# A change to a kernel

A Trainium2 kernel in raw Bass. Each change is traced through the code before it is run; then its result is given, and at the end why.

## The inputs

From the reference program:

~~~python
kernel_name = 'mk_cond_resid_d2_seqx_r2_a05498'
_drawn_inputs = setup_inputs
def setup_inputs(seed: int=0):
    np.random.seed(seed)
    _w = jnp.asarray
    def _rec_inputs():
        import jax
        import jax.numpy as jnp
        _rk = jax.random.key(seed)
        x = -0.000125 + 0.9999 * jax.random.normal(jax.random.fold_in(_rk, 1), (32, 128, 512), jnp.float32)
        _lenS = 128 - jax.random.randint(jax.random.fold_in(_rk, 7), (32,), 0, max(1, 128 // 4) + 1, jnp.int32)
        _lenS2 = 128 - jax.random.randint(jax.random.fold_in(_rk, 8), (32,), 0, max(1, 128 // 4) + 1, jnp.int32)
        cond_1024 = -0.00493535 + 1.00056 * jax.random.normal(jax.random.fold_in(_rk, 11), (32, 512), jnp.float32)
        return (x, cond_1024)
    x, cond_1024 = _rec_inputs()
    def _L0_cond_setup():
        import jax, jax.numpy as jnp
        import numpy as np
        N, T, D, H = (64, 256, 512, 512)
        key = jax.random.key(seed)
        k1, k2, k3, k4 = jax.random.split(key, 4)
        x = jax.random.normal(k1, (N, T, D), dtype=jnp.float32)
        h0 = jax.random.normal(k2, (N, H), dtype=jnp.float32)
        Wx = jax.random.normal(k3, (D, H), dtype=jnp.float32) / np.sqrt(D)
        Wh = jax.random.normal(k4, (H, H), dtype=jnp.float32) / np.sqrt(H)
        b = jnp.zeros((H,), dtype=jnp.float32)
        return {'x': x, 'h0': h0, 'Wx': Wx, 'Wh': Wh, 'b': b}
    _L0_cond_all = _L0_cond_setup()
    _L0_cond_in = {k: v for k, v in _L0_cond_all.items() if k in ('Wx', 'Wh', 'b')}
    del _L0_cond_all
    def _L1_cond_setup():
        import jax, jax.numpy as jnp
        import numpy as np
        import math
        N, T, D, H = (64, 256, 512, 512)
        key = jax.random.key(seed)
        k1, k2, k3, k4 = jax.random.split(key, 4)
        x = jax.random.normal(k1, (N, T, D), dtype=jnp.float32)
        h0 = jax.random.normal(k2, (N, H), dtype=jnp.float32)
        Wx = jax.random.normal(k3, (D, 4 * H), dtype=jnp.float32) / math.sqrt(D)
        Wh = jax.random.normal(k4, (H, 4 * H), dtype=jnp.float32) / math.sqrt(H)
        b = jnp.zeros((4 * H,), dtype=jnp.float32)
        return {'x': x, 'h0': h0, 'Wx': Wx, 'Wh': Wh, 'b': b}
    _L1_cond_all = _L1_cond_setup()
    _L1_cond_in = {k: v for k, v in _L1_cond_all.items() if k in ('Wx', 'Wh', 'b')}
    del _L1_cond_all
    return {'x': x, 'cond_1024': cond_1024, 'L0_cond_Wx': _L0_cond_in['Wx'], 'L0_cond_Wh': _L0_cond_in['Wh'], 'L0_cond_b': _L0_cond_in['b'], 'L1_cond_Wx': _L1_cond_in['Wx'], 'L1_cond_Wh': _L1_cond_in['Wh'], 'L1_cond_b': _L1_cond_in['b']}
def setup_inputs(seed=0):
    import zlib
    import numpy as np
    out = dict(_drawn_inputs(seed))
    spreads = {'L0_cond_b': (0.0, 0.1), 'L1_cond_b': (0.0, 0.295)}
    factors = {}
    for name, (base, spread) in spreads.items():
        noise = np.random.default_rng([zlib.crc32(name.encode()), seed]).standard_normal(out[name].shape)
        drawn = base * np.exp(spread * noise) if base else spread * noise
        out[name] = jnp.asarray(drawn.astype(out[name].dtype))
    for name, factor in factors.items():
        out[name] = (out[name] * factor).astype(out[name].dtype)
    return out
~~~

## The kernel

This version passes the check below. Parts that the changes do not touch are left out, as marked.

~~~python
from contextlib import ExitStack
import concourse.bass as bass
from concourse import mybir
ALU = mybir.AluOpType
ACT = mybir.ActivationFunctionType
F32 = mybir.dt.float32
F16 = mybir.dt.float16
BF16 = mybir.dt.bfloat16
I32 = mybir.dt.int32
P = 128
TG = 4
DMA = 16
LAG = 7
NX = 8
N0 = 2
S1 = 6
G1 = S1 // TG
# ... lines 18 to 23 stand in the diff
def rnn_lstm_kernel(nc, x, h0, WxR, WhR, bR, WxL, WhL, bL, out):
    B, T, D = x.shape
    H = WhR.shape[0]
    J = H // P
    G = WhL.shape[1] // H
    GH = G * H
    GU = G * P
    NG = T // TG
    assert D == H and B * J == P and TG * B == P and J == TG and GU == 512 and B == 32
    ctx = ExitStack()
    with ctx:
# ... lines 35 to 43 left out
        wxl = [[sb(f"wxl_hi{k}", [P, GH], F16) for k in range(J)], [sb(f"wxl_lo{k}", [P, GH], F16) for k in range(J)]]
        wr_raw = [sb("whr_raw", [P, J * H]), sb("wxr_raw", [P, J * H])]
        wr = [[sb(f"whr_{part}", [P, J * H], F16) for part in ("hi", "lo")], [sb(f"wxr_{part}", [P, J * H], F16) for part in ("hi", "lo")]]
        bias_l = sb("bias_l", [P, GU])
        bias_r_0 = sb("bias_r_and_zeros", [P, 2 * P])
        bias_r = bias_r_0[:, 0:P]
        xb = [sb(f"xb{i}", [P, TG, P]) for i in range(NX)]
        xT = [sb(f"xT{i}", [P, J, TG, B]) for i in range(2)]
# ... lines 52 to 62 left out
        gates = sb("gates", [P, GU])
# ... lines 64 to 90 left out
        g_inverses = sb("g_inverses", [P, 6, NG])
# ... lines 92 to 96 left out
        g_scale, g_scale_r = g_inverses[:, 1:3, :], g_inverses[:, 4:6, :]
        OF_H, OF_X = 0, 1
# ... lines 99 to 107 left out
        yA = [wr_raw[OF_H][:, i * 8 * P:(i + 1) * 8 * P].rearrange("p (a k q b) -> p a k q b", a=8, k=2, q=2) for i in range(2)]
        yS = [[wxl_raw[0][:, (2 * part + i) * 448:(2 * part + i + 1) * 448].bitcast(F16) for i in range(2)] for part in (0, 1)]
        peak_row, peak_largest, peak_wide = wxl_raw[2][0:1, 0:4 * P], wxl_raw[2][0:1, 4 * P:4 * P + 4], wxl_raw[3][:, 0:4]
        HALF = 2 * P
# ... lines 112 to 170 left out
        y_split = sem("y_split")
# ... lines 172 to 176 left out
        y_blocks = sem("y_blocks")
# ... lines 178 to 188 left out
        lstm_mm = sem("lstm_product")
        lstm_if_mm = sem("lstm_product_of_i_and_f")
        lstm_pre = sem("lstm_preactivation")
        l_seeded = sem("lstm_bias_in_place")
        lstm_act = sem("lstm_activation")
        lstm_fc = sem("lstm_products_of_c")
        lstm_c = sem("lstm_c")
        lstm_h = sem("lstm_h")
# ... lines 197 to 202 left out
        stored = sem("out_stored")
        stored_by_act = sem("out_stored_by_scalar")
        END = T + LAG
# ... lines 206 to 211 left out
        BATCHES = [(G1, 3)] + [(g, 4) for g in range(4, NG, 4)]
        BY_PRODUCT = 3
        BATCH_AT = [SCALE_AT[OF_X], 12] + [TG * g - 6 for g, _ in BATCHES[2:BY_PRODUCT]] + [TG * g - 7 for g, _ in BATCHES[BY_PRODUCT:]]
# ... lines 215 to 217 left out
        TURN_X_AT.update({4 * g - 4: g for g in range(3, NG)})
        PEAK_AT = {4 * g - 19: [g] for g in range(8, NG)}
# ... lines 220 to 222 left out
        PEAK_ON_ACT_AT = {3: [1], 7: [2], 8: [3], 9: [4], 10: [5, 6, 7]}
        W_BOUND_AT = {1: [(OF_H, 0)], 2: [(OF_H, 1)], 3: [(OF_H, 2)], 4: [(OF_H, 3)], 6: [(OF_X, 0)], 7: [(OF_X, 1), (OF_X, 2)], 8: [(OF_X, 3)]}
        W_HIGH_AT = {5: [(OF_H, 0)], 6: [(OF_H, 1), (OF_H, 2)], 7: [(OF_H, 3)], 9: [(OF_X, 1), (OF_X, 2)], 10: [(OF_X, 3)]}
        W_HIGH_LATE_AT = {8: [(OF_X, 0)]}
# ... lines 227 to 233 stand in the diff
        Y_HALVES_AT.update({4 * g + 4: g for g in range(G1 + 1, G2)})
        T_ORDER = (1, 3, 2, 4)
        T_MADE_AT = {14 + i: range(3 * i, min(32, 3 * i + 3)) for i in range(11)}
        T_HIGH_AT = {k: [(T_ORDER[i // 2], i % 2)] for i, k in enumerate((17, 18, 19, 21, 22, 23, 24, 25))}
        T_LOW_AT = T_HIGH_AT
        TURN_FIRST = range(R0, S2 + LAG - 1)
# ... lines 240 to 244 left out
            return EXCHANGE[OF_X] + i
        def group_scales(eng, g):
            eng.wait_ge(scale_step, X_STEPS * (batch_of(g) + 1))
        def y_turned(g):
# ... lines 249 to 255 stand in the diff
        def gates_psum(s, half):
            if s < S3:
                return ps_l[s % 4][:, half * HALF:(half + 1) * HALF]
            return ps_l[(s - S2) // 2 % 2 * 2 + half][:, s % 2 * HALF:(s % 2 + 1) * HALF]
        def y_splits(s):
            return s // TG - G1 + 1 if s < S2 else G2 - G1 + (s - S2) // 2 + 1
# ... lines 262 to 265 left out
            dst, src = [v[:, rows:2 * rows].rearrange("p (k m n) -> p k m n", k=J // 2, m=2) for v in (halves, whole)]
            return [(halves[:, 0:rows], whole[:, 0:rows])] + [(dst[:, :, 1 - m, :], src[:, :, m, :]) for m in (0, 1)]
        def first_in_halves(g):
            return max(0, S1 - TG * g)
        def in_halves(v, g):
# ... lines 271 to 280 stand in the diff
        raw = [whl_raw, wxl_raw]
        split = [whl, wxl]
        def wait(eng, s, value):
            if value > 0:
                eng.wait_ge(s, value)
# ... lines 286 to 292 stand in the diff
        def unscale_l(s):
            g, _ = group(s)
            return 1.0 if s < N0 else m_unscale[:, :] if s < S1 else unscale[:, g:g + 1]
        def sliced_dram(t, first):
            v = t.rearrange("b t (j u) -> j b t u", j=J)
            return [v[j, :, first:first + TG, :] for j in range(J)]
# ... lines 299 to 302 left out
        def quarter(j):
            return slice(j * B, (j + 1) * B)
        def input_product_done(eng, s):
            if s == 0:
                eng.wait_ge(lstm_mm, 1)
            elif s > 0:
# ... lines 309 to 317 stand in the diff
                eng.dma_start(xb[g % NX][quarter(j), :, :], src).then_inc(x_in[g % NX], DMA)
        @block.sync
        def _(sp):
            def load_chunk(dst, w, k, loaded, behind):
                sp.wait_ge(behind, DMA)
                sp.dma_start(dst, chunk_rows(w, k)).then_inc(loaded, DMA)
            load_x(sp, 0)
            sp.dma_start(wr_raw[OF_X][:, :], WxR.rearrange("(p k) n -> p (k n)", k=J)).then_inc(s_wr[OF_X], DMA)
            sp.dma_start(wr_raw[OF_H][:, :], WhR.rearrange("(p k) n -> p (k n)", k=J)).then_inc(s_wr[OF_H], DMA)
            load_chunk(whl_raw[0][:, :], WhL, 0, s_whl[0], s_wr[OF_X])
            load_chunk(whl_raw[1][:, :], WhL, 1, s_whl[1], s_wr[OF_H])
            load_x(sp, 1)
# ... lines 330 to 335 left out
            load_x(sp, 2)
            sp.wait_ge(s_wxl[2], DMA)
            load_x(sp, 3)
            for g in range(4, NX):
                load_x(sp, g)
            def peaks_to_row(i):
                first, count = BATCHES[i]
                sp.wait_ge(x_peaked, first + count - G1)
                if i == BY_PRODUCT:
                    sp.wait_ge(t_split, 8)
                wait(sp, row_reduced, i - BY_PRODUCT)
                sp.dma_start(peak_row,
                             peaks[:, X_PEAK + first:X_PEAK + first + count]).then_inc(row_loaded, DMA)
            def peaks_to_all(i):
                n = i - BY_PRODUCT
                sp.wait_ge(row_reduced, n + 1)
                wait(sp, scale_step, X_STEPS * (i - 1) + 1 if n > 0 else 0)
                sp.dma_start(peak_wide, peak_largest.unsqueeze(1).broadcast_to([1, P, 4])).then_inc(wide_loaded, DMA)
            for g in range(NG - 1):
# ... lines 355 to 357 left out
                sp.wait_ge(out_done, TG * (g + 1))
                for j, dst in enumerate(sliced_dram(out, g * TG)):
                    sp.dma_start(dst, xb[g % NX][quarter(j), :, :]).then_inc(stored, DMA)
                if g + NX < NG:
                    sp.wait_ge(stored, DMA * J * (g + 1))
                    load_x(sp, g + NX)
            sp.wait_ge(out_done, T - 1)
# ... lines 365 to 374 stand in the diff
            pool.wait_ge(ident_zero, 1)
            nc.gpsimd.affine_select(out=ident[:, :], in_=ident[:, :], compare_op=ALU.not_equal, fill=1.0, base=0,
                                    pattern=[[-1, P]], channel_multiplier=1).then_inc(ident_done, 1)
            nc.gpsimd.memset(ones[:, :], 1.0).then_inc(ones_done, 1)
            nc.gpsimd.memset(bias_r_0[:, P:2 * P], 0.0).then_inc(bias_r_zeros, 1)
            def add_out(s):
                g, t = group(s)
                pool.wait_ge(lstm_h, s + 1)
                if N0 <= s + 1 < T:
                    pool.wait_ge(lstm_lo, s + 2 - N0)
                nc.gpsimd.tensor_tensor(xb[g % NX][:, t, :], xb[g % NX][:, t, :], h_l[s % 2][:, :], ALU.add).then_inc(out_done, 1)
            def add_y(r):
                g, t = group(r)
# ... lines 388 to 392 left out
                nc.gpsimd.tensor_tensor(xb[g % NX][:, t, :], xb[g % NX][:, t, :], h_r[r % 2][:, :], ALU.add).then_inc(y_done, 1)
# ... lines 394 to 396 left out
            def t_piece(i):
                n, chunk, cols = T_ORDER[i // 8], i % 8 // 4, i % 4 * HALF
# ... lines 399 to 409 left out
                nc.gpsimd.tensor_tensor(dst, a, b, ALU.subtract).then_inc(t_made, 1)
            def constants():
                pool.wait_ge(t_split, 4)
                nc.gpsimd.memset(zeros, 0.0).then_inc(const_done, 1)
                nc.gpsimd.tensor_tensor(bias_diff, bias_l[:, 0:HALF], bias_l[:, HALF:GU], ALU.subtract).then_inc(const_done, 1)
            def y_block(s, out, a, b, op):
                y = yA[s // TG % 2][:, :, :, s % TG // 2, :]
                nc.gpsimd.tensor_tensor(y[:, out, :, :], y[:, a, :, :], y[:, b, :, :], op).then_inc(y_blocks, 1)
            def y_in_blocks(s):
                done = 4 * ((s - S2) // 2)
# ... lines 420 to 422 left out
                pool.wait_ge(y_blocks, done + 1)
                y_block(s, 5, 4, 2, ALU.subtract)
                pool.wait_ge(y_blocks, done + 3)
# ... lines 426 to 432 left out
            def add_yT(r):
                g, t = group(r)
                if g >= G2:
                    if t == 0:
# ... lines 437 to 440 left out
                        else:
                            pool.wait_ge(y_split, y_splits(4 * (g - 1) - 1))
                    first = 0 if t % 2 else 2
                    pool.wait_ge(rnn_hT, r + 2)
                    nc.gpsimd.tensor_tensor(yA[g % 2][:, first:first + 2, :, t // 2, :],
# ... lines 446 to 448 left out
                if t == 0:
                    pool.wait_ge(x_turned, g + 1)
                    if g == 2:
                        pool.wait_ge(lstm_mm, N0)
                        pool.wait_ge(w_split[OF_H], 1)
                    if g == 3:
                        input_product_done(pool, TG - 1)
                    if g == 4:
                        input_product_done(pool, S1 - 1)
                        pool.wait_ge(y_split, 1)
                    if g >= 5:
                        pool.wait_ge(y_split, g - 1 - G1)
                pool.wait_ge(rnn_hT, r + 2)
                nc.gpsimd.tensor_tensor(y_turned(g)[:, :, t, :], xT[g % 2][:, :, t, :], hT_r[:, :, :], ALU.add).then_inc(yT_done, 1)
            for k in range(END):
                if 0 <= k - LAG < T - 1:
                    add_out(k - LAG)
                if R0 <= k < RS:
                    add_bias_r16(k)
                for i in T_MADE_AT.get(k, []):
                    t_piece(i)
                if k == CONST_AT:
# ... lines 471 to 477 stand in the diff
                    add_y(k)
        @block.scalar
        def _(act):
            act.dma_start(h0n[:, :], h0.rearrange("b (j u) -> j b u", j=J)).then_inc(s_h0, DMA)
            act.dma_start(bias_rows_r, bR.rearrange("(j u) -> j u", j=J)).then_inc(s_bias_r, DMA)
            act.dma_start(bias_rows_l.rearrange("j (g u) -> j g u", g=G),
                          bL.rearrange("(g j u) -> j g u", g=G, j=J)).then_inc(s_bias_l, DMA)
            act.wait_ge(ones_done, 1)
            nc.scalar.activation(table_first[:, :], ones[:, 0:1], ACT.Sigmoid)
            act.wait_ge(bias_mm, 1)
            nc.scalar.activation(bias_r, ps_l[2][:, 0:P], ACT.Copy).then_inc(bias_done, 1)
            def bias_of_l():
                act.wait_ge(bias_mm, 2)
                nc.scalar.activation(bias_l[:, :], ps_l[1][:, :], ACT.Copy).then_inc(bias_done, 1)
            def seed_step_0():
                act.wait_ge(bias_done, 2)
                act.wait_ge(banks_written, 1)
                nc.scalar.activation(ps_l[0][:, :], bias_l[:, :], ACT.Copy).then_inc(l0_seeded, 1)
            def x16_hi(g):
                act.wait_ge(x_turned, g + 1)
                group_scales(act, g)
                if g - 2 >= RG:
                    act.wait_ge(x_mm, TG * (g - 1))
                nc.scalar.activation(x16[0][g % 2][:, :, :], xT[g % 2][:, :, :, :].rearrange("p k t b -> p k (t b)"), ACT.Copy,
                                     scale=g_scale_r[:, OF_X, g:g + 1]).then_inc(x16_high, 1)
            def y_scale(g):
                first, end = N0 if g == 0 else 0, min(TG, S1 - TG * g)
                act.wait_ge(yT_done, TG * g + end)
                act.wait_ge(m_step, 2)
                y = y_turned(g)[:, :, first:end, :]
                nc.scalar.activation(y, y, ACT.Copy, scale=m_scale[:, :]).then_inc(y_scaled, 1)
            def y_hi(g):
                act.wait_ge(yT_done, TG * (g + 1))
                group_scales(act, g)
                if g == G1:
                    act.wait_ge(lstm_mm, N0)
                    act.wait_ge(w_split[OF_H], J)
                if g - 2 >= G1:
                    input_product_done(act, TG * (g - 1) - 1)
                nc.scalar.activation(in_halves(y16[0][g % 2], g), in_f32(g), ACT.Copy,
                                     scale=g_scale[:, OF_X, g:g + 1]).then_inc(y_high, 1)
# ... lines 519 to 529 stand in the diff
                act.wait_ge(y_split, y_splits(TG * 2))
                if n == 4:
                    act.wait_ge(r_split, 6)
                    act.wait_ge(x_mm, R0)
                nc.scalar.activation(tw[n][0][:, chunk, :], t_block(n, chunk), ACT.Copy,
                                     scale=w_scale[:, OF_X:OF_X + 1]).then_inc(t_high, 1)
            def zero_first(p):
                s = pair_step(p)
                act.wait_ge(const_done, 2)
                sums_taken(act, s - 3)
                nc.scalar.activation(gates_psum(s, 0), zeros, ACT.Copy).then_inc(a_zeroed, 1)
            def bias_second(p):
                s = pair_step(p)
                sums_taken(act, s - 3)
                g, _ = group(s)
                nc.scalar.activation(gates_psum(s + 1, 1), bias_l[:, HALF:GU], ACT.Copy,
                                     scale=g_inverses[:, 0, g:g + 1]).then_inc(b_biased, 1)
            def copy_m1(p):
                s = pair_step(p)
                act.wait_ge(m1_mm, p + 1)
                nc.scalar.activation(gates_psum(s, 1), gates_psum(s, 0), ACT.Copy).then_inc(m1_copied, 1)
            def copy_m7(p):
                s = pair_step(p)
                act.wait_ge(m5_mm, p + 1)
                nc.scalar.activation(gates_psum(s + 1, 0), gates_psum(s + 1, 1), ACT.Copy).then_inc(m7_copied, 1)
            def take_u2(p):
                s = pair_step(p)
                g, _ = group(s)
                act.wait_ge(m6_mm, p + 1)
                wait(act, in_21_done, p)
                nc.scalar.activation(u2, gates_psum(s, 1), ACT.Copy, scale=unscale[:, g:g + 1]).then_inc(u2_out, 1)
            def take_u4(p):
                s = pair_step(p)
                g, _ = group(s)
                act.wait_ge(m5_mm, p + 1)
                sums_taken(act, s - 3)
                nc.scalar.activation(in_22[p % 2], gates_psum(s, 1), ACT.Copy, scale=unscale[:, g:g + 1]).then_inc(u4_out, 1)
            def weight_bound(of, k):
                act.wait_ge((s_whl, s_wxl)[of][k], DMA)
                nc.scalar.activation(split[of][1][k][:, :].bitcast(BF16), raw[of][k][:, :], ACT.Abs,
                                     accum_out=peaks[:, J * of + k:J * of + k + 1]).then_inc(w_peaked[of], 1)
            def peak_by_act(g):
# ... lines 572 to 574 left out
                else:
                    act.wait_ge(w_split[OF_H], J)
                    act.wait_ge(lstm_mm, N0)
# ... lines 578 to 580 left out
            def rnn_weight_bound():
                act.wait_ge(s_wr[OF_H], DMA)
                nc.scalar.activation(wr[OF_H][1][:, :].bitcast(BF16), wr_raw[OF_H][:, :], ACT.Abs,
                                     accum_out=peaks[:, R_PEAK + OF_H:R_PEAK + OF_H + 1]).then_inc(r_peaked, 1)
            def weight_high(of, k):
                act.wait_ge(w_step[of], W_STEPS)
                nc.scalar.activation(split[of][0][k][:, :], raw[of][k][:, :], ACT.Copy,
                                     scale=w_scale[:, of:of + 1]).then_inc(w_high[of], 1)
            def rnn_weight_high(of):
                act.wait_ge(r_step, R_STEPS)
                for dst, src in r_parts(wr[of][0], wr_raw[of]):
                    nc.scalar.activation(dst, src, ACT.Copy, scale=r_scale[:, of:of + 1]).then_inc(r_high[of], 1)
            def other_half_out(r):
# ... lines 594 to 597 left out
                nc.scalar.activation(xr[r % 2][64:128, :], ps_r[r % 2][0:64, P:2 * P], ACT.Copy,
                                     scale=unscale_r[0:64, g:g + 1]).then_inc(r16_out, 1)
            def seed_f32(r):
# ... lines 601 to 603 left out
                nc.scalar.activation(ps_r[r % 2][:, 0:P], bias_r, ACT.Copy).then_inc(r_seeded, 1)
            def seed_r(r):
# ... lines 606 to 610 left out
                nc.scalar.activation(ps_r[r % 2][:, 0:2 * P], bias_r_0[:, :], ACT.Copy,
                                     scale=g_inverses[:, 3, g:g + 1]).then_inc(r_seeded, 1)
            def rnn_h_hi(r):
                g = (r + 1) // TG
# ... lines 615 to 617 left out
                nc.scalar.activation(hT_r_hi[:, :, :], hT_r[:, :, :], ACT.Copy, scale=g_scale_r[:, OF_H, g:g + 1]).then_inc(rnn_hi, 1)
            def seed_l(s):
                g, _ = group(s)
                if s == N0:
                    act.wait_ge(bias_done, 2)
                    act.wait_ge(m_step, 2)
                sums_taken(act, s - 4)
                if s >= S1:
                    group_scales(act, g)
                nc.scalar.activation(ps_l[s % 4][:, :], bias_l[:, :], ACT.Copy,
                                     scale=m_scale[:, :] if s < S1 else g_inverses[:, 0, g:g + 1]).then_inc(l_seeded, 1)
            def gates_from_psum(s):
                act.wait_ge(lstm_mm, s + 1)
                wait(act, lstm_h, s)
                sums = ps_l[s % 4]
                nc.scalar.activation(gates[:, 0:2 * P], sums[:, 0:2 * P], ACT.Sigmoid, scale=unscale_l(s)).then_inc(lstm_act, 1)
                nc.scalar.activation(gates[:, 3 * P:GU], sums[:, 3 * P:GU], ACT.Tanh, scale=unscale_l(s)).then_inc(lstm_act, 1)
                nc.scalar.activation(gates[:, 2 * P:3 * P], sums[:, 2 * P:3 * P], ACT.Sigmoid, scale=unscale_l(s)).then_inc(lstm_act, 1)
            def gate_values(s):
                act.wait_ge(lstm_pre, 2 * (s - S2) + 1)
                nc.scalar.activation(gates[:, 0:2 * P], pre_l[:, 0:2 * P], ACT.Sigmoid).then_inc(lstm_act, 1)
# ... lines 639 to 644 stand in the diff
            def rnn_tanh(r):
                if r < R0:
                    act.wait_ge(rnn_mm, r + 1)
                else:
                    act.wait_ge(rnn_pre, r + 1 - R0)
                wait(act, y_done, r - 1)
                nc.scalar.activation(h_r[r % 2][:, :], ps_r[r % 2][:, 0:P] if r < R0 else pre_r[:, :], ACT.Tanh).then_inc(rnn_h, 1)
            for k in range(END):
                n, t = k // TG, k % TG
# ... lines 654 to 659 stand in the diff
                        zero_first(pair_at(k))
                    if pair_at(k - 1) is not None and k - LAG + 2 < S3:
                        take_u2(pair_at(k - 1))
# ... lines 663 to 668 stand in the diff
                        seed_l(k - LAG + 2)
                    for n_t, chunk in T_HIGH_AT.get(k, []):
                        t_block_high(n_t, chunk)
                    for of, chunk in W_HIGH_AT.get(k, []):
# ... lines 673 to 679 left out
                if S2 <= k - 3 < T and k % 2:
                    y_pair_hi(k - 3)
                if R0 <= k < T:
# ... lines 683 to 685 left out
                if k < T:
# ... lines 687 to 701 left out
                if RS <= k + 2 < T:
                    seed_r(k + 2)
                if R0 - 1 <= k < T - 1:
# ... lines 705 to 707 left out
                if k == LAG - 1:
                    seed_l(N0)
# ... lines 710 to 714 left out
                    for of, chunk in W_HIGH_AT.get(k, []):
                        weight_high(of, chunk)
                    for of, chunk in W_BOUND_AT.get(k, []):
                        weight_bound(of, chunk)
# ... lines 719 to 726 stand in the diff
            dve.wait_ge(ident_done, 1)
            nc.vector.tensor_copy(spread_j.rearrange("p (j b) -> p j b", j=J),
                                  ident[0:J, 0:J].unsqueeze(2).broadcast_to([J, J, B])).then_inc(spread_j_done, 1)
            def start_state():
                dve.wait_ge(s_h0, DMA)
                nc.vector.transpose(hT_r[:, :, :], by_chunk(h0n[:, :])).then_inc(rnn_hT, 1)
                nc.vector.transpose(h0T[:, :].rearrange("p (k b) -> p k b", k=J), by_chunk(h0n[:, :])).then_inc(h0_turned, 1)
            def turn_x(g):
                x_loaded(dve, g)
                if g >= 2:
                    dve.wait_ge(yT_done, TG * (g - 1))
                    if g - 2 <= RG:
                        dve.wait_ge(x_mm, min(R0, TG * (g - 1)))
                    if g - 2 >= RG:
                        dve.wait_ge(x16_split, g - 1 - RG)
                nc.vector.transpose(xT[g % 2][:, :, :, :].rearrange("p k t b -> p t k b"),
                                    xb[g % NX][:, :, :].rearrange("p t (l k) -> p t k l", k=J)).then_inc(x_turned, 1)
            def x16_lo(g):
                dve.wait_ge(x16_high, g - RG + 1)
                nc.vector.scalar_tensor_tensor(out=x16[1][g % 2][:, :, :],
                                               in0=xT[g % 2][:, :, :, :].rearrange("p k t b -> p k (t b)"),
                                               scalar=g_scale_r[:, OF_X, g:g + 1], in1=x16[0][g % 2][:, :, :],
                                               op0=ALU.mult, op1=ALU.subtract).then_inc(x16_split, 1)
            def peak_of_x(g):
                x_loaded(dve, g)
                if g == 8:
                    dve.wait_ge(x_peaked, g - G1)
                nc.vector.tensor_reduce(peaks[:, X_PEAK + g:X_PEAK + g + 1], xb[g % NX][:, :, :].rearrange("p t u -> p (t u)"),
                                        mybir.AxisListType.X, ALU.max, apply_absolute_value=True).then_inc(x_peaked, 1)
# ... lines 756 to 763 stand in the diff
                                               scalar=g_scale[:, OF_X, g:g + 1], in1=in_halves(y16[0][g % 2], g),
                                               op0=ALU.mult, op1=ALU.subtract).then_inc(y_split, 1)
            def spread(exchange, n):
                dve.wait_ge(peaks_T, exchange + 1)
# ... lines 768 to 771 left out
                nc.vector.tensor_scalar(peak_diag[0:n, 0:n], ident[0:n, 0:n], peak_col[0:n, :], None, ALU.mult).then_inc(peaks_diag, 1)
            def unit_and_products(first, inverse_h, inverse_x, scale, least, done, steps):
                unit = factors[:, first:first + 1]
                nc.vector.tensor_scalar(unit, inverse_h, inverse_x, least, ALU.max, ALU.mult).then_inc(done, 1)
                dve.wait_ge(done, steps + 1)
                nc.vector.tensor_scalar(factors[:, first + 1:first + 3], scale[:, :], unit, None, ALU.mult).then_inc(done, 1)
            def weight_scale(of):
                col, done = slice(of, of + 1), w_step[of]
# ... lines 780 to 785 left out
                nc.vector.tensor_reduce(w_peak[:, col], bounds, mybir.AxisListType.X, ALU.max).then_inc(done, 1)
                dve.wait_ge(done, 1)
                nc.vector.tensor_scalar(w_peak[:, col], w_peak[:, col], 2.0 ** -60, None, ALU.max).then_inc(done, 1)
                dve.wait_ge(done, 2)
                nc.vector.tensor_scalar(w_power[:, col].bitcast(I32), w_peak[:, col].bitcast(I32), 0x7F800000, None,
                                        ALU.bitwise_and).then_inc(done, 1)
                dve.wait_ge(done, 3)
                nc.vector.tensor_scalar(w_inverse[:, col], w_power[:, col], 2.0 ** -12, None, ALU.mult).then_inc(done, 1)
                dve.wait_ge(done, 4)
                nc.vector.reciprocal(w_scale[:, col], w_inverse[:, col]).then_inc(done, 1)
                dve.wait_ge(done, 5)
                if of == OF_H:
                    nc.vector.tensor_scalar(m_unscale[:, :], w_inverse[:, 0:1], 2.0 ** -14, None, ALU.mult).then_inc(m_step, 1)
                    dve.wait_ge(m_step, 1)
                    nc.vector.reciprocal(m_scale[:, :], m_unscale[:, :]).then_inc(m_step, 1)
            def lstm_unit():
                done = w_step[OF_X]
                dve.wait_ge(peaks_all, EXCHANGE[OF_X] + 1)
                nc.vector.tensor_reduce(wxl_bound[:, 0:1], ps_pk[:, P:P + J], mybir.AxisListType.X, ALU.max).then_inc(done, 1)
                dve.wait_ge(done, W_STEPS + 1)
                nc.vector.tensor_scalar(wxl_bound[:, 1:2], wxl_bound[:, 0:1], 2.0 ** -60, 2.0 ** -12, ALU.max, ALU.mult).then_inc(done, 1)
                dve.wait_ge(done, W_STEPS + 2)
                nc.vector.tensor_scalar(wxl_bound[:, 2:3].bitcast(I32), wxl_bound[:, 1:2].bitcast(I32), 0x7F800000, None,
                                        ALU.bitwise_and).then_inc(done, 1)
                dve.wait_ge(done, W_STEPS + 3)
# ... lines 811 to 824 left out
            def x_power(i):
# ... lines 826 to 835 left out
                dve.wait_ge(done, X_STEPS * i + 1)
                nc.vector.tensor_scalar(g_power[:, cols].bitcast(I32), g_bound[:, cols].bitcast(I32), 0x7F800000, None,
                                        ALU.bitwise_and).then_inc(done, 1)
            def reduce_row(i):
                n = i - BY_PRODUCT
                dve.wait_ge(row_loaded, DMA * (n + 1))
                wait(dve, wide_loaded, DMA * n)
                nc.vector.tensor_reduce(peak_largest, peak_row.rearrange("o (p c) -> o c p", c=4), mybir.AxisListType.X,
                                        ALU.max).then_inc(row_reduced, 1)
            def x_products(i):
# ... lines 846 to 851 left out
                nc.vector.tensor_tensor(g_products[:, :, cols], g_power[:, cols].unsqueeze(1).broadcast_to(shape),
                                        factors[:, :].unsqueeze(2).broadcast_to(shape), ALU.mult).then_inc(scale_step, 1)
            def x_inverses(i):
# ... lines 855 to 857 left out
                nc.vector.reciprocal(g_inverses[:, :, cols], g_products[:, :, cols]).then_inc(scale_step, 1)
            def rnn_weight_peak():
                dve.wait_ge(s_wr[OF_X], DMA)
                nc.vector.tensor_reduce(peaks[:, R_PEAK + OF_X:R_PEAK + OF_X + 1], wr_raw[OF_X][:, :], mybir.AxisListType.X, ALU.max,
                                        apply_absolute_value=True).then_inc(r_peaked, 1)
            def rnn_weight_low(of):
                dve.wait_ge(r_high[of], 3)
                for (dst, src), (high, _) in zip(r_parts(wr[of][1], wr_raw[of]), r_parts(wr[of][0], wr_raw[of])):
                    nc.vector.scalar_tensor_tensor(out=dst, in0=src, scalar=r_scale[:, of:of + 1],
                                                   in1=high, op0=ALU.mult, op1=ALU.subtract).then_inc(r_split, 1)
            def weight_low(of, k):
                dve.wait_ge(w_high[of], k + 1)
                nc.vector.scalar_tensor_tensor(out=split[of][1][k][:, :], in0=raw[of][k][:, :], scalar=w_scale[:, of:of + 1],
                                               in1=split[of][0][k][:, :], op0=ALU.mult, op1=ALU.subtract).then_inc(w_split[of], 1)
            def t_block_low(n, chunk):
                dve.wait_ge(t_high, 2 * T_ORDER.index(n) + chunk + 1)
                nc.vector.scalar_tensor_tensor(out=tw[n][1][:, chunk, :], in0=t_block(n, chunk), scalar=w_scale[:, OF_X:OF_X + 1],
                                               in1=tw[n][0][:, chunk, :], op0=ALU.mult, op1=ALU.subtract).then_inc(t_split, 1)
            def sums_with_bias(s):
                if s < S3:
                    dve.wait_ge(lstm_mm, s + 1)
                else:
                    dve.wait_ge(lstm_if_mm, s - S3 + 1)
                added = [bias_l[:, 0:HALF], bias_l[:, HALF:GU]]
                if s % 2:
                    p = (s - S2) // 2
                    added = [in_21[p % 2], in_22[p % 2]]
                    dve.wait_ge(in_21_done, p + 1)
                    dve.wait_ge(u4_out, p + 1)
                for half in (0, 1):
                    if half == 1 and s >= S3:
                        dve.wait_ge(lstm_mm, s + 1)
                    nc.vector.scalar_tensor_tensor(out=pre_l[:, half * HALF:(half + 1) * HALF], in0=gates_psum(s, half),
# ... lines 891 to 897 stand in the diff
                    dve.wait_ge(c_zero, 1)
                wait(dve, lstm_c, s)
                nc.vector.tensor_tensor(fc[:, :], gates[:, P:2 * P], c[:, :], ALU.mult).then_inc(lstm_fc, 1)
                dve.wait_ge(lstm_act, 4 * s + 2)
                nc.vector.tensor_tensor(ig[:, :], gates[:, 0:P], gates[:, 3 * P:GU], ALU.mult).then_inc(lstm_fc, 1)
                dve.wait_ge(lstm_fc, 2 * s + 2)
                nc.vector.tensor_tensor(c[:, :], fc[:, :], ig[:, :], ALU.add).then_inc(lstm_c, 1)
            def hidden(s):
                n, m = s + 1, s + 2 - N0
                dve.wait_ge(lstm_act, 4 * s + 4)
                if N0 <= n < T:
                    factor = 2.0 ** 14 if n < S1 else g_scale[:, OF_H, n // TG:n // TG + 1]
# ... lines 910 to 912 left out
                    nc.vector.scalar_tensor_tensor(out=h_hi[:, :], in0=gates[:, 2 * P:3 * P], scalar=factor, in1=tanh_c[:, :],
                                                   op0=ALU.mult, op1=ALU.mult).then_inc(lstm_hi, 1)
                    dve.wait_ge(lstm_hi, m)
                    dve.wait_ge(lstm_mm, n)
                    nc.vector.transpose(hT_hi[:, :, :], by_chunk(h_hi[:, :])).then_inc(lstm_hT_hi, 1)
                wait(dve, out_done, s - 1)
                if n == T:
                    dve.wait_ge(y_done, T)
                nc.vector.tensor_tensor(h_l[s % 2][:, :], gates[:, 2 * P:3 * P], tanh_c[:, :], ALU.mult).then_inc(lstm_h, 1)
                if n < N0:
                    dve.wait_ge(lstm_h, n)
                    nc.vector.transpose(hT_l[:, :, :], by_chunk(h_l[s % 2][:, :])).then_inc(lstm_hT, 1)
                elif n == T:
                    g, t = group(s)
                    dve.wait_ge(lstm_h, n)
                    dve.wait_ge(out_done, s)
                    nc.vector.tensor_tensor(xb[g % NX][:, t, :], xb[g % NX][:, t, :], h_l[s % 2][:, :], ALU.add).then_inc(out_done, 1)
                else:
                    dve.wait_ge(lstm_h, n)
                    wait(dve, lstm_hT_lo, m - 1)
                    nc.vector.scalar_tensor_tensor(out=h_lo[:, :], in0=h_l[s % 2][:, :], scalar=factor, in1=h_hi[:, :],
                                                   op0=ALU.mult, op1=ALU.subtract).then_inc(lstm_lo, 1)
                    dve.wait_ge(lstm_lo, m)
                    nc.vector.transpose(hT_lo[:, :, :], by_chunk(h_lo[:, :])).then_inc(lstm_hT_lo, 1)
            def rnn_add_r16(r):
# ... lines 938 to 942 left out
                nc.vector.scalar_tensor_tensor(out=pre_r[:, :], in0=ps_r[r % 2][:, 0:P], scalar=unscale_r[:, g:g + 1],
                                               in1=xr[r % 2][:, :], op0=ALU.mult, op1=ALU.add).then_inc(rnn_pre, 1)
            def rnn_h_lo(r):
                g, n = (r + 1) // TG, r + 2 - R0
                dve.wait_ge(rnn_hi, n)
                nc.vector.scalar_tensor_tensor(out=hT_r_lo[:, :, :].rearrange("p k b -> p (k b)"),
# ... lines 949 to 951 left out
                                               op0=ALU.mult, op1=ALU.subtract).then_inc(rnn_lo, 1)
# ... lines 953 to 1029 left out
        def _(pe):
            def gate_slice(w, j):
                return w[:, :].rearrange("p (g j u) -> p j g u", j=J, u=P)[:, j, :, :]
# ... lines 1033 to 1056 left out
            def recurrent_l(s):
                if s < N0:
# ... lines 1059 to 1063 left out
                    last.then_inc(lstm_mm, 1)
# ... lines 1065 to 1077 left out
                last.then_inc(lstm_mm, 1)
            def recurrent_halves(s):
                m = s + 1 - N0
                def parts_of(half, *parts):
                    for h_part, w_part in parts:
                        for k in range(J):
                            for j in range(J):
                                last = nc.tensor.matmul(gates_psum(s, half)[quarter(j), :], (hT_hi, hT_lo)[h_part][:, k, :],
                                                        gate_slice(whl[w_part][k], j)[:, 2 * half:2 * half + 2, :], start=False,
                                                        stop=(h_part == 1 and k == J - 1), skip_group_check=True)
# ... lines 1088 to 1092 left out
                parts_of(0, (1, 0)).then_inc(lstm_if_mm, 1)
                parts_of(1, (1, 0)).then_inc(lstm_mm, 1)
            def product_l(s):
                g, t = group(s)
                pe.wait_ge(l_seeded, s - N0 + 1)
                if s < S1:
                    if s == N0 or t == 0:
                        pe.wait_ge(y_scaled, g + 1)
                    for k in range(J):
                        for j in range(J):
                            last = nc.tensor.matmul(ps_l[s % 4][quarter(j), :], y_turned(g)[:, k, t, :], gate_slice(wxl_raw[k], j),
                                                    start=False, stop=False, skip_group_check=True)
# ... lines 1105 to 1108 left out
                if s == S1 or t == 0:
                    pe.wait_ge(y_split, g - G1 + 1)
                for y_part, w_part in ((0, 0), (0, 1), (1, 0)):
                    for k in range(J):
                        for j in range(J):
# ... lines 1114 to 1119 stand in the diff
                block = {1: 1, 2: 2, 3: 6, 4: 0, 5: 3, 6: 4, 7: 5}[n]
                at = gates_psum(*{1: (s, 0), 2: (s, 0), 3: (s, 1), 5: (s, 1), 6: (s, 1), 4: (s + 1, 0), 7: (s + 1, 1)}[n])
                for y_part, w_part, k in parts:
                    stationary = yS[y_part][g % 2].rearrange("p (a k q b) -> p a k q b", a=7, k=2, q=2)[:, block, k, t // 2, :]
                    if n == 1:
                        weights = wxl[w_part][k][:, 0:GH // 2]
                    elif n == 2:
                        weights = wxl[w_part][2 + k][:, 0:GH // 2]
                    elif n == 3:
                        weights = wxl[w_part][2 + k][:, GH // 2:GH]
                    else:
                        weights = tw[{4: 4, 5: 1, 6: 2, 7: 3}[n]][w_part][:, k, :]
                    weights = weights.rearrange("p (g j u) -> p j g u", g=2, j=J)
                    for j in range(J):
                        last = nc.tensor.matmul(at[quarter(j), :], stationary, weights[:, j, :, :], start=False,
                                                stop=(y_part == 1 and k == 1), skip_group_check=True)
                if done is not None:
                    last.then_inc(done, 1)
            ALL = [(0, 0, 0), (0, 0, 1), (0, 1, 0), (0, 1, 1), (1, 0, 0), (1, 0, 1)]
            def pair_first(p):
                s = pair_step(p)
                pe.wait_ge(y_split, y_splits(s))
# ... lines 1142 to 1166 left out
            def product_r(r):
                g, t = group(r)
                if r == 0:
                    pe.wait_ge(s_wr[OF_X], DMA)
# ... lines 1171 to 1173 left out
                for k in range(J):
                    for j in range(J):
                        last = nc.tensor.matmul(ps_r[r % 2][quarter(j), 0:P], xT[g % 2][:, k, t, :],
                                                wr_raw[OF_X][:, k * H + j * P:k * H + (j + 1) * P], start=False, stop=False,
                                                skip_group_check=True)
                last.then_inc(x_mm, 1)
            def recurrent_r(r):
# ... lines 1181 to 1183 left out
                for k in range(J):
                    for j in range(J):
                        last = nc.tensor.matmul(ps_r[r % 2][quarter(j), 0:P], hT_r[:, k, :],
                                                wr_raw[OF_H][:, k * H + j * P:k * H + (j + 1) * P], start=False, stop=(k == J - 1),
                                                skip_group_check=True)
# ... lines 1189 to 1206 left out
            def product_r16(r):
# ... lines 1208 to 1216 left out
                for x_part, w_part in ((0, 0), (0, 1), (1, 0)):
                    for k in (0, 1):
                        for p in (0, 1):
                            for c in (0, 1):
                                last = nc.tensor.matmul(ps_r[r % 2][quarter(2 * p + c), 0:2 * P],
# ... lines 1222 to 1224 left out
                                                        skip_group_check=(r >= RS))
# ... lines 1226 to 1258 left out
            for k in range(END):
# ... lines 1260 to 1308 left out
                    recurrent_r(LAG)
                    step_0_input(3)
                    for chunk in (1, 2, 3):
                        step_1_input(chunk)
                if N0 <= k - LAG + 2 < S1:
# ... lines 1314 to 1319 stand in the diff
                    pair_second(pair_at(k - 1))
                if k >= IN_PAIRS:
                    next_product_r(k + 1)
                if LAG < k < R0:
                    recurrent_r(k)
                if R0 <= k < T:
# ... lines 1326 to 1350 left out
~~~

## The check

Each version is built for the chip and then run in the instruction-level simulator with its race detector on. The run must end, and the outputs must be finite and agree with the reference within bounds. A version can fail by a data race, a semaphore race, a deadlock, NaN or inf, wrong values, a read of memory that it has not written, or a refusal by the build. The simulator fills memory that was never written with NaN and refuses most reads of bytes that still belong to an earlier tile. The race detector takes semaphore waits and drains, with what follows from them, as order. Queue order serves between TensorE's matmuls and transposes, except in the row-tile case below; on another engine it does not order a compute instruction's write after an earlier compute instruction's read, whatever the distance. It also counts as data races, when nothing orders them, two engines on one PSUM bank and 32-partition quadrant, reads included; two matmuls from different row tiles of one tiling mode into one bank and quadrant; and two Pool instructions in which different Q7 cores both read or both write the same 16 partitions, the cores being counted from each operand's start partition. A wait on an engine's compute instruction covers its earlier compute instructions. Most reads of SBUF or PSUM bytes last written under another tensor's name are refused, padding included.

## Change 1, to the kernel above

~~~diff
--- before.py
+++ after.py
@@ -18,6 +18,8 @@
 S2 = 20
 G2 = S2 // TG
 S3 = 120
+S4 = 124
+G4 = S4 // TG
 R0 = 14
 RG = R0 // TG
 RS = R0 + 2
@@ -227,7 +229,7 @@
         R_HIGH_AT = {5: OF_X, 11: OF_H}
         X16_AT = {12: RG}
         X16_AT.update({4 * g - 2: g for g in range(RG + 1, NG)})
-        LAST_PRODUCTS = 9
+        LAST_PRODUCTS = 8
         STEP_0_AT = {2: [0], 3: [1], 4: [2], 5: [3]}
         Y_SCALE_AT = {6: 0, 7: 1}
         Y_HALVES_AT = {11: G1}
@@ -249,7 +251,7 @@
             return yT[g if g < 3 else (g - 3) % 2]
         def pair_at(k):
             s = k - LAG + 3
-            return (s - S2) // 2 if S2 <= s < T and s % 2 == 0 else None
+            return (s - S2) // 2 if S2 <= s < S4 and s % 2 == 0 else None
         IN_PAIRS = S2 + LAG - 1
         def pair_step(p):
             return S2 + 2 * p
@@ -271,10 +273,12 @@
             return v[:, :, first_in_halves(g) * B:TG * B]
         def in_f32(g):
             return y_turned(g)[:, :, first_in_halves(g):TG, :].rearrange("p k t b -> p k (t b)")
-        def y_pair(v, t):
-            return v.rearrange("p (a q b) -> p a q b", q=2, b=B)[:, :, t // 2, :]
+        def y_pair(v, g, t):
+            blocks = v.rearrange("p (a q b) -> p a q b", q=2, b=B)[:, :, t // 2, :]
+            return blocks if g < G4 else blocks[:, 0:8, :]
         def y_pair_f32(g, t):
-            return yA[g % 2][:, 1:8, :, t // 2, :].rearrange("p a k b -> p (a k) b")
+            blocks = yA[g % 2][:, 1:8, :, t // 2, :] if g < G4 else yA[g % 2][:, 0:4, :, t // 2, :]
+            return blocks.rearrange("p a k b -> p (a k) b")
         def t_block(n, chunk):
             rows = wxl_raw[chunk if n in (1, 3) else 2 + chunk]
             return rows[:, 0:GH // 2] if n in (1, 4) else rows[:, GH // 2:GH]
@@ -286,7 +290,7 @@
         def group(step):
             return step // TG, step % TG
         def sums_taken(eng, s):
-            if 0 <= s < S2:
+            if 0 <= s < S2 or s >= S4:
                 eng.wait_ge(lstm_act, 4 * s + 3)
             elif s >= S2:
                 eng.wait_ge(lstm_pre, 2 * (s - S2 + 1))
@@ -309,9 +313,9 @@
                 eng.wait_ge(xl_mm, s)
         def x_loaded(eng, g):
             eng.wait_ge(x_in[g % NX], DMA * J * (g // NX + 1))
-        def store_last(eng, j):
-            done = stored if j < 2 else stored_by_act
-            eng.dma_start(sliced_dram(out, T - TG)[j][:, TG - 1, :], xb[(NG - 1) % NX][quarter(j), TG - 1, :]).then_inc(done, DMA)
+        def store_last(eng, j, done):
+            eng.dma_start(out.rearrange("b t (j u) -> j t b u", j=J)[j:j + 2, T - 1, :, :],
+                          xb[(NG - 1) % NX][j * B:(j + 2) * B, TG - 1, :]).then_inc(done, DMA)
         block = ctx.enter_context(nc.Block())
         def load_x(eng, g):
             for j, src in enumerate(sliced_dram(x, g * TG)):
@@ -365,10 +369,9 @@
             for j, dst in enumerate(sliced_dram(out, T - TG)):
                 sp.dma_start(dst[:, 0:TG - 1, :], xb[(NG - 1) % NX][quarter(j), 0:TG - 1, :]).then_inc(stored, DMA)
             sp.wait_ge(out_done, T)
-            for j in (0, 1):
-                store_last(sp, j)
-            sp.wait_ge(stored, DMA * (J * (NG + 1) - 2))
-            sp.wait_ge(stored_by_act, 2 * DMA)
+            store_last(sp, 0, stored)
+            sp.wait_ge(stored, DMA * (J * NG + 1))
+            sp.wait_ge(stored_by_act, DMA)
         @block.gpsimd
         def _(pool):
             nc.gpsimd.memset(ident[:, :], 0.0).then_inc(ident_zero, 1)
@@ -471,7 +474,7 @@
                     constants()
                 if pair_at(k - 1) is not None:
                     add_in_21(pair_at(k - 1))
-                if S2 <= k - 2 < T and k % 2 == 0:
+                if S2 <= k - 2 < S4 and k % 2 == 0:
                     y_in_blocks(k - 2)
                 if k < T:
                     add_yT(k)
@@ -519,11 +522,12 @@
             def y_pair_hi(s):
                 g, t = group(s)
                 act.wait_ge(yT_done, s + 2)
-                act.wait_ge(y_blocks, 4 * ((s - S2) // 2 + 1))
+                if s < S4:
+                    act.wait_ge(y_blocks, 4 * ((s - S2) // 2 + 1))
                 group_scales(act, g)
                 act.wait_ge(t_split, 4)
                 wait(act, pair_mm, (s - S2) // 2 - 3)
-                nc.scalar.activation(y_pair(yS[0][g % 2], t), y_pair_f32(g, t), ACT.Copy,
+                nc.scalar.activation(y_pair(yS[0][g % 2], g, t), y_pair_f32(g, t), ACT.Copy,
                                      scale=g_scale[:, OF_X, g:g + 1]).then_inc(y_high, 1)
             def t_block_high(n, chunk):
                 act.wait_ge(t_made, 8 * T_ORDER.index(n) + 4 * (chunk + 1))
@@ -639,6 +643,20 @@
                 act.wait_ge(lstm_pre, 2 * (s - S2) + 2)
                 nc.scalar.activation(gates[:, 3 * P:GU], pre_l[:, 3 * P:GU], ACT.Tanh).then_inc(lstm_act, 1)
                 nc.scalar.activation(gates[:, 2 * P:3 * P], pre_l[:, 2 * P:3 * P], ACT.Sigmoid).then_inc(lstm_act, 1)
+            def seed_halves(s):
+                g, _ = group(s)
+                sums_taken(act, s - 3 - s % 2)
+                for half in (0, 1):
+                    nc.scalar.activation(gates_psum(s, half), bias_l[:, half * HALF:(half + 1) * HALF], ACT.Copy,
+                                         scale=g_inverses[:, 0, g:g + 1]).then_inc(l_seeded, 1)
+            def gates_from_halves(s):
+                act.wait_ge(lstm_h, s)
+                act.wait_ge(lstm_if_mm, s - S3 + 1)
+                nc.scalar.activation(gates[:, 0:2 * P], gates_psum(s, 0), ACT.Sigmoid, scale=unscale_l(s)).then_inc(lstm_act, 1)
+                act.wait_ge(lstm_mm, s + 1)
+                sums = gates_psum(s, 1)
+                nc.scalar.activation(gates[:, 3 * P:GU], sums[:, P:2 * P], ACT.Tanh, scale=unscale_l(s)).then_inc(lstm_act, 1)
+                nc.scalar.activation(gates[:, 2 * P:3 * P], sums[:, 0:P], ACT.Sigmoid, scale=unscale_l(s)).then_inc(lstm_act, 1)
             def cell_tanh(s):
                 act.wait_ge(lstm_c, s + 1)
                 nc.scalar.activation(tanh_c[:, :], c[:, :], ACT.Tanh).then_inc(lstm_act, 1)
@@ -654,6 +672,8 @@
                 if 0 <= k - LAG:
                     if k - LAG < S2:
                         gates_from_psum(k - LAG)
+                    elif k - LAG >= S4:
+                        gates_from_halves(k - LAG)
                     else:
                         gate_values(k - LAG)
                     if pair_at(k) is not None:
@@ -663,6 +683,9 @@
                     cell_tanh(k - LAG)
                     if pair_at(k - 1) is not None and k - LAG + 2 >= S3:
                         take_u2(pair_at(k - 1))
+                    if S4 <= k - LAG + 3 < T and (k - LAG + 3) % 2 == 0:
+                        seed_halves(k - LAG + 3)
+                        seed_halves(k - LAG + 4)
                     if k - LAG + 3 < S1:
                         seed_l(k - LAG + 3)
                     if S1 <= k - LAG + 2 < S2:
@@ -719,8 +742,7 @@
                 if k == R_SCALE_AT - 1:
                     rnn_weight_bound()
             act.wait_ge(out_done, T)
-            for j in (2, 3):
-                store_last(act, j)
+            store_last(act, 2, stored_by_act)
         @block.vector
         def _(dve):
             nc.vector.memset(c[:, :], 0.0).then_inc(c_zero, 1)
@@ -756,8 +778,8 @@
             def y_pair_lo(s):
                 g, t = group(s)
                 dve.wait_ge(y_high, y_splits(s))
-                nc.vector.scalar_tensor_tensor(out=y_pair(yS[1][g % 2], t), in0=y_pair_f32(g, t), scalar=g_scale[:, OF_X, g:g + 1],
-                                               in1=y_pair(yS[0][g % 2], t), op0=ALU.mult, op1=ALU.subtract).then_inc(y_split, 1)
+                nc.vector.scalar_tensor_tensor(out=y_pair(yS[1][g % 2], g, t), in0=y_pair_f32(g, t), scalar=g_scale[:, OF_X, g:g + 1],
+                                               in1=y_pair(yS[0][g % 2], g, t), op0=ALU.mult, op1=ALU.subtract).then_inc(y_split, 1)
             def y_lo(g):
                 dve.wait_ge(y_high, g - G1 + 1)
                 nc.vector.scalar_tensor_tensor(out=in_halves(y16[1][g % 2], g), in0=in_f32(g),
@@ -891,7 +913,7 @@
                                                    scalar=unscale_l(s),
                                                    in1=added[half], op0=ALU.mult, op1=ALU.add).then_inc(lstm_pre, 1)
             def cell(s):
-                if s >= S2:
+                if S2 <= s < S4:
                     sums_with_bias(s)
                 dve.wait_ge(lstm_act, 4 * s + 1)
                 if s == 0:
@@ -1114,6 +1136,19 @@
                             last = nc.tensor.matmul(ps_l[s % 4][quarter(j), :], y16[y_part][g % 2][:, k, t * B:(t + 1) * B],
                                                     gate_slice(wxl[w_part][k], j), start=False, stop=False, skip_group_check=True)
                 last.then_inc(xl_mm, 1)
+            def product_in_halves(s):
+                g, t = group(s)
+                pe.wait_ge(y_split, y_splits(s))
+                pe.wait_ge(l_seeded, S2 - N0 + 2 * (s - S4 + 1))
+                blocks = [y.rearrange("p (a k q b) -> p a k q b", a=7, k=2, q=2)[:, 0 if t % 2 else 2:, :, t // 2, :]
+                          for y in (yS[0][g % 2], yS[1][g % 2])]
+                for y_part, w_part in ((0, 0), (0, 1), (1, 0)):
+                    for half in (0, 1):
+                        for k in range(J):
+                            for j in range(J):
+                                nc.tensor.matmul(gates_psum(s, half)[quarter(j), :], blocks[y_part][:, k // 2, k % 2, :],
+                                                 gate_slice(wxl[w_part][k], j)[:, 2 * half:2 * half + 2, :],
+                                                 start=False, stop=False, skip_group_check=True)
             def block_product(p, n, parts, done=None):
                 s = pair_step(p)
                 g, t = group(s)
@@ -1314,6 +1349,8 @@
                     product_l(k - LAG + 2)
                 if S1 <= k - LAG + 1 < S2:
                     product_l(k - LAG + 1)
+                if S4 <= k - LAG + 2 < T:
+                    product_in_halves(k - LAG + 2)
                 if pair_at(k - 2) is not None:
                     pair_last(pair_at(k - 2))
                 if pair_at(k - 1) is not None:
~~~

### Trace

1. Hunks in order.
   - `S4 = 124`, `G4 = 31`.
   - `LAST_PRODUCTS` goes from 9 to 8.
   - `pair_at` ends at `S4`.
   - `y_pair` and `y_pair_f32` take 8 sub-blocks when g = 31.
   - `sums_taken` gets a branch for s >= 124.
   - `store_last` moves two j slices per DMA, with final waits on `stored` and `stored_by_act`.
   - `y_in_blocks` stops at 124, and so does the `y_blocks` wait.
   - Scalar gets `seed_halves` (PSUM `ps_l`, `l_seeded`) and `gates_from_halves`, both called in its loop.
   - Vector takes the new `y_pair` arguments, and `sums_with_bias` runs only for 20..123.
   - TensorE gets `product_in_halves`, called with `k - LAG + 2`.

2. Stores. The `NG - 1` = 31 groups give 124 DMAs, the three-step store gives 4 and the last gives 1. That is 129 = `J * NG + 1`. Scalar adds 1 on `stored_by_act`. The DRAM side is [2, 32, 128] and the SBUF side [64, 128]. The `h0n` load already pairs [4, 32, 128] with 128 partitions, in the same j, b order, so rows match. This closes.

3. Blocks of y. `yS` has 448 fp32 columns, so 896 fp16 = 7 * 2 * 2 * 32. With `(a q b)` there are 14 sub-blocks, and `0:8` is blocks 0..3. `yA[:, 0:4]` is 4 * 2 = 8 sub-blocks, so shapes agree. `add_yT` writes `first = 0 if t % 2 else 2`, and the product reads from `0 if t % 2 else 2:` with `[:, k // 2, k % 2, :]`. For t = 0 that is blocks 2, 3; for t = 1 it is 0, 1. Writer and reader agree, and `yS` blocks now start at `yA` block 0.

4. Reuse of `yS[0][1]` and `yS[1][1]`. Step 124 waits `pair_mm` >= 52 - 3 = 49. The earlier user of q = 0 is step 116, pair 48, which makes the count 49. Step 126 waits 50, for pair 49. `y_splits` gives 57 for 124/125 and 58 for 126/127, one increment per call. This holds.

5. Pair tail. The last pair is p = 51 (steps 122, 123). `lstm_pre` ends at 2 * 104 = 208. `y_blocks` ends at 208, and nothing later waits on more.

6. Which banks hold the last steps? `gates_psum` for s >= 120 gives `ps_l[(s - S2) // 2 % 2 * 2 + half][:, s % 2 * HALF:...]`.
   - Step 124: `ps_l[0]` and `ps_l[1]`, columns 0:256. Step 125: the same two banks, columns 256:512.
   - Steps 126 and 127: `ps_l[2]` and `ps_l[3]`.

7. Seeds against earlier users. At k = 128 scalar calls `seed_halves(124)` and `seed_halves(125)`; both resolve to `sums_taken(act, 121)`, so `lstm_pre` >= 204. Step 121 was the last user of banks 0 and 1. Scalar's own earlier reads of them, `take_u2` and `take_u4` among them, are covered: `sums_with_bias(121)` waits `in_21_done` and `u4_out`. At k = 130, seeds of 126 and 127 wait 208, reached in `cell(123)` before anything that needs the new seeds. No deadlock.

8. Semaphore `l_seeded`. `seed_l` runs for 2..19, giving 18. The two halves of 124 make 19 and 20, and 125 makes 21 and 22. `product_in_halves(124)` waits `S2 - N0 + 2 * (s - S4 + 1)` = 20, and 125 waits 22. Each wait covers the seeds of its own columns.

9. Does product 124 also wait until the seed of 125 has left the shared bank? After count 20, TensorE may write `ps_l[0][:, 0:256]` and `ps_l[1][:, 0:256]`. Scalar's next two instructions write `ps_l[0][:, 256:512]` and `ps_l[1][:, 256:512]`. Different columns, but the same banks and all four quadrants. The Trainium skill's PSUM page says a TensorE write and a ScalarE write in one bank and quadrant collide at disjoint columns too, and asks for guards by bank.

10. Other orders that could cover it.
   - `y_split` >= 57 comes from `y_pair_lo(124)`, which waits `y_high` of `y_pair_hi(124)` at scalar k = 127, before the seeds.
   - Product 124 is issued at k = 129. The recurrent product of 122 needs `hidden(121)`, which waits `lstm_act` 4 * 121 + 4. That is `cell_tanh(121)`, placed just before the seeds in scalar iteration 128.
   - A wait on `hidden(122)` would cover the seeds. It belongs to the recurrent product of 123. In 6..19 a step's recurrent product must follow `product_l(k - LAG + 1)`, and in the same slot it would follow product 124 as well.
   - `pair_last(51)` runs at k = 128. Its scalar partners depend on `m5_mm`. The lines that call `copy_m7` and `take_u4` are left out. Only a call in scalar iteration 128 after the seeds would close the gap, and no printed line shows one.

11. Next pair. Product 126 waits `l_seeded` >= 24, while the seed of 127 makes 25 and 26 in banks 2 and 3. The same gap appears, and here no pair product remains: `pair_at(k - 2)` is None from k = 129 on. So even a late `copy_m7` could not cover this one. The TensorE waits before product 126 (k = 131) reach `hidden(123)`, whose `cell_tanh(123)` precedes the seeds of k = 130.

12. Readers in the shared banks. Product 125 is queued before the recurrent product of 124, so it precedes scalar's reads of 124. The recurrent product of 125 waits for h of 124, hence for `lstm_act` after those reads. Within step 124, scalar reads half 0 in bank 0 while TensorE finishes half 1 in bank 1. These hold.

13. Gate columns. Half 1 holds gates 2 and 3; `sums[:, P:2 * P]` feeds tanh and `sums[:, 0:P]` sigmoid. The counts of `lstm_act` stay four a step. Whether `wxl[0..1]` keep their upper columns (the `tw` definitions) and where `LAST_PRODUCTS` acts are left out.

14. Forecast. Values, counts and stores look sound. The fault is the pair of seeds in one bank guarded only by the first seed's count: seed 127 against product 126, and very likely seed 125 against product 124. No printed line orders them, so the race detector should report a PSUM bank conflict. What remains uncertain is an unseen wait on TensorE.

Verdict before the run: it fails with a data race (chance of passing: 21 in 100).

### Result

The version failed with a data race.

~~~text
PsumBankConflict: PSUM bank conflict (core 0): PE WRITE(ps_l0) and the earlier Activation WRITE(ps_l0) both use PSUM bank 0, partitions 0-31, and nothing orders them: the earlier instruction is Activation instruction #1548 and engine PE is only synchronized with Activation instructions through #1547.
Prior Instruction I-5989 : ACT Activation wait:S[lstm_preactivation]>=204 out=[dt.float32@ps_l0_set+256:[[512, 128], [1, 256]]] in=[dt.float32@bias_l_set:[[512, 128], [1, 256]], 0, dt.float32@g_inverses_set+31:[[192, 128], [1, 1]], 0] func=ActivationFunctionType.Copy  update:S[lstm_bias_in_place]++1
Current Instruction I-32929 :  PE Matmult wait:S[lstm_bias_in_place]>=20 out=[dt.float32@ps_l0_set:[[512, 32], [1, 256]]] in=[dt.float16@wxl_hi0_set:[[2048, 128], [512, 2], [1, 128]], dt.float16@wxl_raw0_set+1152:[[4096, 128], [1, 32]]] start_tensor_calc=False stop_tensor_calc=False tile_size=(128, 32) tile_position=(0, 0) 
~~~

## Trying a fix

Step 9 found it, and step 11 its twin. Instruction I-5989 writes `ps_l0+256`, seed 125's first half, count 21; I-32929 is product 124, waiting for 20. Both products of a pair must wait for all four seeds: 22 for 124 and 125, 26 for 126 and 127.

~~~diff
--- before.py
+++ after.py
@@ -1140,5 +1140,5 @@
                 g, t = group(s)
                 pe.wait_ge(y_split, y_splits(s))
-                pe.wait_ge(l_seeded, S2 - N0 + 2 * (s - S4 + 1))
+                pe.wait_ge(l_seeded, S2 - N0 + 4 * ((s - S4) // 2 + 1))
                 blocks = [y.rearrange("p (a k q b) -> p a k q b", a=7, k=2, q=2)[:, 0 if t % 2 else 2:, :, t // 2, :]
                           for y in (yS[0][g % 2], yS[1][g % 2])]
~~~

The new counts are 22, 22, 26 and 26, so every seed of both shared banks precedes the pair's first product. Scalar issues the four seeds of a pair back to back after one `lstm_pre` value, reached without the products that wait for those seeds, so no cycle appears. The 26 increments suffice. What remains is a fault in left-out lines that the first hid, such as weights of `wxl` overwritten by `tw` or the shift of `LAST_PRODUCTS`; a pass is likely. Chance of passing: 80 in 100.

The patched version passed the check.

The pass confirms that waits of 22 and 26 close the conflict, and that no fault hidden behind it shows in the simulator; the patched version was not run on a chip. The patch cures the fault. It gives up the overlap of products 124 and 126 with the seeds of 125 and 127. The same line mends both pairs, though no run reported the second pair alone. The forecast's doubts about `wxl` and `LAST_PRODUCTS` rested on left-out lines.

## Why change 1 failed

The rule that decides the case comes from the check and from the Trainium skill's PSUM page: two engines on one bank and quadrant conflict even at disjoint columns. A count of seeds therefore has to go by bank. In steps 2 to 19 `seed_l` fills a whole bank of one step with one activation, so one count per step covered it. Before the change the last steps took the pair path instead.

A chip would be harmed if the accesses overlap. The same page says that such a collision raises `PSUM_COLLISION` and that the ScalarE write is mostly dropped, which would lose bias of step 125.

The trace in hindsight. Steps 9 and 11 decided it, and both hold. Step 10 left open whether a TensorE wait on a later scalar instruction, in left-out lines, closed the gap for 124. The message settles that: nothing ordered TensorE past the second seed. The instance of step 11 was not reported, and in the patched version its wait is 26.

Steps 10, 12 and 13 rested partly on left-out TensorE and scalar lines. The patched version's pass settles for the simulator the doubts about reader order and `wxl` columns. Step 3's block choice fits the message: 896 + 2 * 128 = 1152, the printed offset in `wxl_raw0_set`.

To carry over. When a change packs two steps' accumulators into one PSUM bank and seeds both from ScalarE or VectorE, check that every seed into that bank and quadrant is ordered against every matmul there, by the matmul's own wait or by another that covers it, and not just the seeds of the matmul's own columns.
